# A change to a kernel

A Trainium2 kernel in raw Bass. Each change is traced through the code before it is run; then its result is given, and at the end why.

## The inputs

From the reference program:

~~~python
kernel_name = 'mk_conv_seq_d4_conv_nhwc768_r4_d43897'
~~~

The reference program's inputs, by name, type and shape:

~~~text
x: float32 [4, 16, 16, 192]
L0_conv_norm1_scale: float32 [192]
L0_conv_norm1_bias: float32 [192]
L0_conv_qkv_w: float32 [192, 576]
L0_conv_qkv_b: float32 [576]
L0_conv_rel_pos_h: float32 [27, 16]
L0_conv_rel_pos_w: float32 [27, 16]
L0_conv_proj_w: float32 [192, 192]
L0_conv_proj_b: float32 [192]
L0_conv_norm2_scale: float32 [192]
L0_conv_norm2_bias: float32 [192]
L0_conv_fc1_w: float32 [192, 768]
L0_conv_fc1_b: float32 [768]
L0_conv_fc2_w: float32 [768, 192]
L0_conv_fc2_b: float32 [192]
L1_conv_w1: float32 [8, 24, 24, 2]
L1_conv_b1: float32 [8, 24, 2]
L1_conv_w2: float32 [8, 24, 24, 2]
L1_conv_b2: float32 [8, 24, 2]
L2_conv_ln1_w: float32 [192]
L2_conv_ln1_b: float32 [192]
L2_conv_qkv_w: float32 [192, 576]
L2_conv_qkv_b: float32 [576]
L2_conv_proj_w: float32 [192, 192]
L2_conv_proj_b: float32 [192]
L2_conv_rel_pos_h: float32 [27, 16]
L2_conv_rel_pos_w: float32 [27, 16]
L2_conv_ln2_w: float32 [192]
L2_conv_ln2_b: float32 [192]
L2_conv_fc1_w: float32 [192, 768]
L2_conv_fc1_b: float32 [768]
L2_conv_fc2_w: float32 [768, 192]
L2_conv_fc2_b: float32 [192]
L3_conv_w1: float32 [2, 8, 24, 24]
L3_conv_b1: float32 [2, 8, 24]
L3_conv_w2: float32 [2, 8, 24, 24]
L3_conv_b2: float32 [2, 8, 24]
~~~

## The kernel

This version passes the check below. Parts that the changes do not touch are left out, as marked.

~~~python
from contextlib import ExitStack
import numpy as np
import concourse.bass as bass
from concourse import mybir
F32 = mybir.dt.float32
ALU = mybir.AluOpType
ACT = mybir.ActivationFunctionType
AX = mybir.AxisListType.X
IMAGES, SIDE, CH = 4, 16, 192
WIN = 14
EDGE = SIDE - WIN
PLACES = SIDE * SIDE
TOKENS = IMAGES * PLACES
TILES = TOKENS // 128
HALF = CH // 2
REST = CH - 128
QUART = CH // 4
SHIFT = 64 - QUART
PADDED = 2 * CH + 2 * SHIFT
HEADS, HD = 12, 16
SLOTS = HEADS // 4
GROUP = 2 * HD
CHUNKS = 3
HID = 4 * CH
HID_TILES = HID // 128
MAIN_KEYS = WIN * WIN
RIGHT = IMAGES * WIN * EDGE
LOW = IMAGES * EDGE * SIDE
MAX_ROW, ONE_ROW = 2 * WIN, GROUP - 1
EDGE_QUERIES = (RIGHT, LOW)
CORNER_PADS = EDGE * (WIN - EDGE)
EDGE_KEYS = (RIGHT + WIN * (WIN - EDGE), LOW + CORNER_PADS + (WIN - EDGE) * WIN)
CODED = 128 + CORNER_PADS
BIG = 1e30
HALF_COLS = SIDE // 2 + 1
MODES = SIDE * HALF_COLS
MCHUNK = MODES // 2
FULL = 128
LEFT = MODES - FULL
LEFT_AT = IMAGES * FULL
OUT_ORDER = (1, 3, 0, 2)
LAMBDA = 0.01
EPS = (1e-6, 1e-5)
SPECTRAL_LOADS = 13
WEIGHTS_MIXED = 9
PLACE = np.r_[0:HALF, CH - 1:HALF - 1:-1]
FOLD = HALF + 1
FOLDED = 1 + 3 * IMAGES
WARM_UPS = 3
V_STEP = 4 * GROUP + HD
V_BLOCK = (0, 4 * GROUP, 2 * V_STEP)
VALUE_HALF = (0, 1, 0)
def _places():
    h, w = np.divmod(np.arange(PLACES), SIDE)
    return h, w
def _keys(places, n):
    out = np.zeros((GROUP, n), np.float32)
    out[MAX_ROW] = 1.0
    for at in range(n):
        if at < len(places) and places[at] is not None:
            i, j = places[at]
            out[i, at] = out[WIN + j, at] = 4.0
        else:
            out[ONE_ROW, at] = -BIG
    return np.tile(out, (4, 1))
def _edge_places():
    right = [(b, r, w) for b in range(IMAGES) for r in range(WIN) for w in range(WIN, SIDE)]
    low = [(b, r, w) for b in range(IMAGES) for r in range(WIN, SIDE) for w in range(SIDE)]
    pads = ([(i, j) for i in range(WIN) for j in range(EDGE, WIN)],
            [(i, j) for i in range(EDGE) for j in range(EDGE, WIN)] + [(i, j) for i in range(EDGE, WIN) for j in range(WIN)])
    return (right, low), pads
def _edge_keys():
    real, pads = _edge_places()
    return np.stack([_keys([(r % WIN, w % WIN) for b, r, w in real[e]] + pads[e], 3 * 128) for e in range(2)], 1)
def _edge_codes():
    real, _ = _edge_places()
    asking, asked = np.zeros((2, 32, 2, 2, 128), np.float32), np.zeros((2, 32, 2, 2, CODED), np.float32)
    asking, asked = asking[0], asked[0]
    for kind in range(2):
        rows = HD * (1 - kind) + np.arange(2 * IMAGES)
        for e in range(2):
            for at, (b, r, w) in enumerate(real[e]):
                one = b + IMAGES * (e == 1 and w >= WIN)
                asking[rows[one], kind, e, at] = 1.0
                asked[rows, kind, e, at] = -BIG
                asked[rows[one], kind, e, at] = 0.0
        asked[rows[:IMAGES], kind, 1, LOW:LOW + CORNER_PADS] = -BIG
    return np.tile(asking, (4, 1, 1, 1)), np.tile(asked, (4, 1, 1, 1))
def _slot_columns():
    out = np.zeros((GROUP, 2 * SLOTS + 1), np.float32)
    for slot in range(SLOTS):
        rows = slice(HD, GROUP) if slot == 1 else slice(0, HD)
        out[rows, slot] = HD ** -0.5
        out[rows, SLOTS + slot] = 1.0
    out[ONE_ROW, 2 * SLOTS] = 1.0
    return np.tile(out, (4, 1))
def _group(half, r):
    at = HALF * half + QUART * r
    return slice(at, at + QUART)
def _read(r):
    return slice(SHIFT * (1 - r), SHIFT * (1 - r) + QUART)
def _by_modes(table, left):
    out = np.zeros((128, 2 + IMAGES, PLACES))
    out[:, 0:2] = table[:, :FULL].transpose(1, 0, 2)
    for b, rows in enumerate(left):
        for (part, k), (sign, src) in rows.items():
            at = LEFT * (IMAGES * part + k)
            out[at:at + LEFT, 2 + b] = sign * table[src, FULL:]
    return out
# ... lines 110 to 134 left out
    for half in range(2):
# ... lines 136 to 145 left out
        "chan_back": chan_back.reshape(128, 2, 2 * FOLD),
        "ident": np.eye(128),
        "slot_cols": _slot_columns(),
        "keys": _keys([(r, w) if r < WIN and w < WIN else None for r in range(SIDE) for w in range(SIDE)], PLACES),
        "edge_keys": _edge_keys(),
    }
    made["query_codes"], made["key_codes"] = _edge_codes()
    return {k: np.ascontiguousarray(v, np.float32) for k, v in made.items()}
PROJ = [("c", chunk, part, "dve" if chunk else "act") for part in range(2) for chunk in range(CHUNKS)]
PROJ += [("v", n, 0, "act") for n in range(IMAGES)] + [("v_edge", n, 0, "act") for n in range(2)]
PROJ += [("rel_w", n, 0, "act") for n in range(SIDE // 2)] + [("rel_h", n, 0, "dve") for n in range(SIDE // 2)]
def job_bank(j):
    return (4 + j) % 8
def taken_out(j):
    who = PROJ[j][3]
    return who, sum(p[3] == who for p in PROJ[:j + 1])
def produced(j):
    return sum(4 if p[0] in ("rel_h", "rel_w") else 1 for p in PROJ[:j + 1])
def job(kind, group, part):
    return [p[:3] for p in PROJ].index((kind, group, part))
RIGHT_WIN, LOW_WIN = IMAGES, IMAGES + 1
GROUPS = [(slot, b) for slot in range(2) for b in range(IMAGES)]
GROUPS += [(slot, b) for slot in range(SLOTS) for b in (RIGHT_WIN, LOW_WIN)]
GROUPS += [(SLOTS - 1, b) for b in range(IMAGES)]
N_GROUPS = len(GROUPS)
AHEAD = 2
P_RING = 2
M_RING = 3
OUT_AT = {b: GROUPS.index((SLOTS - 1, b)) + 1 for b in range(IMAGES)}
EDGES = [n for n, (_, b) in enumerate(GROUPS) if b >= IMAGES]
def queries(b):
    return MAIN_KEYS if b < IMAGES else EDGE_QUERIES[b - IMAGES]
def key_tiles(b):
    return 2 if b < IMAGES else 3
def parts(b):
    return 2 if b < IMAGES else 1
FIRST = 2
def in_pairs(h):
    return h >= 2 * FIRST
def scored(h):
    return 4 * (h + 1) if h < 2 * FIRST else 8 * FIRST + 2 * (h + 1 - 2 * FIRST)
def quarter(steps, q):
    return range(-(-steps * q // 4), -(-steps * (q + 1) // 4))
Y_EDGES, R_EDGES = 4, 4 + SLOTS
def edge_masked(n):
    return R_EDGES + 2 * n + 1
def edge_ready(n):
    return R_EDGES + 2 * n + 2
def out_bank(b):
    return b if b < 2 else 4 + b
def weighed_in(n):
    return {N_GROUPS - 3: 2, N_GROUPS - 2: 3, N_GROUPS - 1: 7}.get(n, 4)
def sums_turned(n):
    return 3 * n + 1
def inverted(n):
    return 3 * n + 2
def inverses_turned(n):
    return 3 * n + 3
def attended(n):
    return n + 1
def divided(n):
    return sum((1, 2, 0)[slot] for slot, _ in GROUPS[:n]) + 1
def max_landed(n):
    return n % M_RING, 16 * 4 * (n // M_RING + 1)
class Named:
    pass
def build(nc, t, out):
    ctx = ExitStack()
    with ctx:
        def sb(name, shape):
            return ctx.enter_context(nc.sbuf_tensor(name, shape, F32))
        def sem(name):
            return ctx.enter_context(nc.semaphore(name))
        m = Named()
        m.banks = ctx.enter_context(nc.psum_tensor("banks", [128, 8, 512], F32))
        m.bank = [m.banks[:, i] for i in range(8)]
        m.x_padded = sb("x_tok", [128, IMAGES, PADDED])
        m.x = m.x_padded[:, :, SHIFT:SHIFT + 2 * CH].rearrange("k b (t c) -> k b t c", t=2)
        m.xb = sb("x_plus_bias", [128, IMAGES, 2, CH])
        m.yT = sb("yT", [128, 2, TOKENS])
        m.xn = sb("normed", [128, TILES, CH])
        m.yEdge = sb("yT_edges", [128, 2, 2, 128])
        m.v = sb("v_and_ones", [128, TILES + 3, SLOTS * V_STEP])
        m.edgeQ = sb("edge_q", [128, SLOTS, 2, 128])
        m.edgeR = sb("edge_rel", [128, SLOTS, 2, 128])
        m.edgeK = sb("edge_k", [128, SLOTS, 2, 3 * 128])
        m.stats = sb("stats", [128, TILES, 6])
        m.meanvar = sb("meanvar", [128, TILES, 2])
        m.var, m.std, m.rstd = (sb(n, [128, TILES]) for n in ("var_eps", "std", "rstd"))
        m.negmax = sb("negmax", [128, 2, 32])
        m.negmaxT = sb("negmaxT", [128, M_RING, 32])
# ... lines 237 to 240 left out
        m.part = sb("divided_part", [128, 2, MAIN_KEYS])
# ... lines 242 to 245 left out
        def carve(base, at, rows, *dims):
            n = int(np.prod(dims))
            view = base[0:rows, at:at + n]
            names = "abcde"[:len(dims)]
            if len(dims) > 1:
                view = view.rearrange(f"p ({' '.join(names)}) -> p {' '.join(names)}",
                                      **{k: d for k, d in zip(names, dims)})
            return view, at + n
        m.q, at = carve(att, 0, 128, SLOTS, TOKENS)
        m.r, at = carve(att, at, 128, SLOTS, TOKENS)
        m.k, at = carve(att, at, 128, 2, TOKENS)
# ... lines 257 to 260 left out
        m.xf, at = carve(arena, 0, 128, 2, 2, IMAGES * MODES)
        m.o2, at = carve(arena, at, 128, 2, IMAGES, CH)
        m.o2_left, at = carve(arena, at, 128, CH)
        m.clip1, at = carve(arena, at, 128, 2, 2 * CH)
        m.o1, at = carve(arena, at, 128, 2, 2, IMAGES * MODES)
        m.mix, at = carve(arena, 0, 128, IMAGES, 2, 2, FOLD)
        m.ef, at = carve(arena, at, 128, 2, 2, 2, FOLD)
        m.hpart, at = carve(arena, at, 128, 2, 2 * MODES)
        m.z, at = carve(arena, at, 128, 2, IMAGES, MODES)
        m.an, at = carve(arena, at, 128, 2, IMAGES * MODES)
        m.ak, at = carve(arena, at, 128, 2, IMAGES * MODES)
        qflat = att
        m.o1n, at = carve(qflat, 0, 128, 2, 2, IMAGES * MODES)
        m.o2k, at = carve(qflat, at, 128, 2, IMAGES * MODES)
        m.s, at = carve(qflat, at, 128, 2, IMAGES * MODES)
        m.clip3, at = carve(qflat, at, 128, 2, IMAGES * MODES)
        m.hs, at = carve(qflat, at, 128, 2, IMAGES * MODES)
        m.hef, at = carve(qflat, at, 128, 2, 2, MODES)
        m.gb, at = carve(qflat, at, 128, 2, IMAGES, CH)
        m.gb_left, at = carve(qflat, at, 128, CH)
        m.folded, at = carve(qflat, at, 128, IMAGES, 2, 2, FOLD)
# ... lines 282 to 286 left out
        ATT = ("vecs", "qkv", "rel", "cols", "rows", "proj", "fc1", "fc2")
# ... lines 288 to 308 left out
        spare_set, ones_set, v_ones_set = sem("spare_set"), sem("ones_set"), sem("v_ones_set")
# ... lines 310 to 313 left out
        def stage(name, takers="act dve"):
            s = Named()
            s.pe = sem(f"{name}_pe")
            s.act = sem(f"{name}_act") if "act" in takers else None
            s.dve = sem(f"{name}_dve") if "dve" in takers else None
            return s
        def attention_sems(l):
            s = Named()
            s.loaded = {n: sem(f"{n}{l}_loaded") for n in ("vecs", "qkv", "rel", "rows", "late")}
            s.proj_in, s.out_proj = stage(f"proj_in{l}"), stage(f"out_proj{l}", "dve")
            s.fc1, s.fc2 = stage(f"fc1{l}", "act"), stage(f"fc2{l}", "dve")
            s.ln = []
            for k in range(2):
                n = stage(f"ln{l}_{k}")
                n.stats, n.mean, n.var, n.std, n.rstd, n.done = (sem(f"ln{l}_{k}_{q}") for q in ("stats", "mean", "var", "std", "rstd", "done"))
                s.ln.append(n)
            s.bias_scaled, s.bias_added = sem(f"bias_scaled{l}"), sem(f"bias_added{l}")
            s.k_moved, s.edge_inputs = sem(f"k_moved{l}"), sem(f"edge_inputs{l}")
            s.scores, s.max, s.maxT = sem(f"scores{l}"), sem(f"max{l}"), sem(f"maxT{l}")
            s.max_rows = [sem(f"max_rows{l}_{n}") for n in range(M_RING)]
            s.turned = [sem(f"turned{l}_{pair}") for pair in range(2)]
            s.probs, s.pv = sem(f"probs{l}"), sem(f"pv{l}")
            s.pv_out, s.inverted, s.weighed = sem(f"pv_out{l}"), sem(f"inverted{l}"), sem(f"weighed{l}")
            s.divided = sem(f"divided{l}")
            return s
        A = [attention_sems(0), attention_sems(1)]
        S1 = Named()
# ... lines 341 to 349 left out
        def raster(ap):
            return ap.rearrange("k (b r w) -> k b r w", b=IMAGES, r=SIDE)
        def inner(ap):
            return raster(ap)[:, :, 0:WIN, 0:WIN]
        def window(ap, e):
            return raster(ap)[:, :, 0:WIN, WIN:SIDE] if e == 0 else raster(ap)[:, :, WIN:SIDE, :]
        def as_window(ap, e):
            n = EDGE_QUERIES[e]
            return ap[:, 0:n].rearrange("k (b r w) -> k b r w", b=IMAGES, r=WIN if e == 0 else EDGE)
        def by_columns(ap):
            return ap.rearrange("k (b w r) -> k b w r", b=2, r=SIDE)
        def row(j):
            return slice(GROUP * j, GROUP * (j + 1))
        def queries_of(slot, b, j):
            if b < IMAGES:
                return inner(m.q[row(j), slot])[:, b], inner(m.r[row(j), slot])[:, b]
            n, e = queries(b), b - IMAGES
            return m.edgeQ[row(j), slot, e, 0:n], m.edgeR[row(j), slot, e, 0:n]
        def keys_of(slot, b, j, tile):
            if b < IMAGES:
                at = PLACES * b + 128 * tile
                return m.k[row(j), slot // 2, at:at + 128], c["keys"][row(j), 128 * tile:128 * (tile + 1)]
            at, e = slice(128 * tile, 128 * (tile + 1)), b - IMAGES
            return m.edgeK[row(j), slot, e, at], c["edge_keys"][row(j), e, at]
        def values_of(slot, b, j, tile):
            at = 2 * b + tile if b < IMAGES else TILES + b - IMAGES if tile == 0 else TILES + 2
            lo = V_BLOCK[slot] + GROUP * j
            return m.v[:, at, lo:lo + GROUP]
        def v_part(slot, half, tiles=slice(None), rows=slice(None)):
            heads = m.v[rows, tiles, V_BLOCK[slot]:V_BLOCK[slot] + 4 * GROUP].rearrange("k t (h c) -> k t h c", c=GROUP)
            return heads[:, :, :, HD * half:HD * (half + 1)]
        def v_values(tile, rows=slice(None)):
            wide = m.v[rows, tile, 0:SLOTS * V_STEP].rearrange("k (s n) -> k s n", s=SLOTS)
            return wide[:, :, 0:4 * GROUP].rearrange("k s (h c) -> k s h c", c=GROUP)[:, :, :, 0:HD]
        def channels(padded, b, tile, half):
            at = CH * tile + HALF * half
            return padded[:, b, at:at + 128]
        def wait_for(eng, st, who, n):
            eng.wait_ge(st.act if who == "act" else st.dve, n)
# ... lines 389 to 391 left out
        def split(ap, b):
            return ap[..., FULL * b:FULL * (b + 1)], ap[..., LEFT_AT + LEFT * b:LEFT_AT + LEFT * (b + 1)]
        block = ctx.enter_context(nc.Block())
        @block.sync
        def _(sp):
# ... lines 397 to 400 left out
            def load(l, name, s):
                sp.dma_start(w[l][name][:], t[f"{name}{l}"]).then_inc(s, 16)
# ... lines 403 to 423 left out
            for l in range(2):
                s = A[l]
                if l == 1:
                    sp.wait_ge(A[0].proj_in.pe, produced(len(PROJ) - 1))
                    load(1, "qkv", s.loaded["qkv"])
                    load(1, "rel", s.loaded["rel"])
# ... lines 430 to 437 left out
                if l == 0:
                    sp.wait_ge(s.loaded["qkv"], 16)
                    load_late()
                else:
                    sp.wait_ge(S1.inv.pe, IMAGES)
                    sp.dma_start(c["space_back"][:], t["space_back"]).then_inc(space_back_loaded, 16)
                wait_for(sp, s.proj_in, *taken_out(job("c", 2, 1)))
                for j in range(4):
                    sp.dma_start(m.k[GROUP * j:GROUP * j + HD, 1], m.k[GROUP * j + HD:GROUP * (j + 1), 1]).then_inc(s.k_moved, 16)
                sp.wait_ge(s.edge_inputs, R_EDGES)
                for n, (slot, b) in enumerate(GROUPS):
                    sp.wait_ge(s.maxT, n + 1)
                    for block in range(4):
                        lo, src = 32 * block, m.negmaxT[:, n % M_RING, :]
                        if b >= IMAGES:
                            dst, src = m.edgeR[MAX_ROW::GROUP, slot, b - IMAGES, lo:lo + 32], src[lo:lo + 4]
                        else:
                            dst = m.r[MAX_ROW::GROUP, slot, PLACES * b:PLACES * (b + 1)].rearrange("j (a q) -> j a q", a=2)[:, :, lo:lo + 32]
                            src = src[lo:lo + 8]
# ... lines 457 to 461 left out
                sp.wait_ge(S3.inv.dve, n + 1)
                sp.dma_start(out_dram[b], m.xb[:, b]).then_inc(stored, 16)
            sp.wait_ge(stored, 16 * IMAGES)
        @block.gpsimd
        def _(pool):
            pool.memset(m.v[:, TILES:TILES + 3, :], 0.0).then_inc(v_ones_set, 1)
            pool.wait_ge(v_ones_set, 1)
            for slot in range(SLOTS):
                pool.memset(v_part(slot, 1 - VALUE_HALF[slot]), 1.0).then_inc(v_ones_set, 1)
            def attention(l, x_ready):
                s, wl = A[l], w[l]
                pool.wait_ge(s.ln[0].act, 2)
                pool.wait_ge(s.ln[0].dve, 2)
                for half in range(2):
                    for e in range(2):
                        pool.tensor_copy(as_window(m.yEdge[:, half, e], e), window(m.yT[:, half], e)).then_inc(s.edge_inputs, 1)
                pool.wait_ge(s.proj_in.dve, taken_out(job("rel_h", SIDE // 2 - 1, 0))[1])
                for slot in range(SLOTS):
                    pool.tensor_copy(as_window(m.edgeR[:, slot, 0], 0), window(m.r[:, slot], 0)).then_inc(s.edge_inputs, 1)
                pool.wait_ge(s.loaded["vecs"], 16 * 2)
                pool.wait_ge(ident_loaded, 16 * 2)
                pool.wait_ge(edges_loaded, 16 * 3)
                def edge(n):
                    slot, b = GROUPS[EDGES[n]]
                    e = b - IMAGES
# ... lines 487 to 490 left out
                    if slot == 2:
                        pool.wait_ge(s.k_moved, 16 * 4)
                    pool.tensor_scalar(as_window(m.edgeK[:, slot, e], e), window(m.k[:, slot // 2], e),
                                       c["slot_cols"][:, SLOTS + slot:SLOTS + slot + 1], None, ALU.mult).then_inc(s.edge_inputs, 1)
                    bias = wl["vecs"][:, 13 + slot:14 + slot]
                    pool.tensor_scalar(m.edgeK[:, slot, e, real:CODED], c["key_codes"][:, kind, e, real:CODED], bias, None, ALU.add)
                    pool.tensor_copy(m.edgeK[:, slot, e, CODED:], bias.broadcast_to([128, 3 * 128 - CODED]))
                    pool.wait_ge(s.edge_inputs, edge_masked(n))
                    pool.tensor_tensor(m.edgeK[:, slot, e, 0:real], m.edgeK[:, slot, e, 0:real], c["key_codes"][:, kind, e, 0:real], ALU.add)\
                        .then_inc(s.edge_inputs, 1)
                def divide(n):
                    slot, b = GROUPS[n]
# ... lines 503 to 531 left out
                        pool.tensor_tensor(m.xb[:, b], m.x[:, b], wl["rows"][:, 0:1].broadcast_to([128, 2, CH]), ALU.add)\
# ... lines 533 to 536 left out
                    pool.tensor_tensor(m.xb[:, b], m.x[:, b], wl["rows"][:, 1:2].broadcast_to([128, 2, CH]), ALU.add)\
# ... lines 538 to 565 left out
        def _(pe):
            mm = nc.tensor.matmul
            def turn_norm(ln, bank0, g):
                for i in range(4):
                    pe.wait_ge(ln.done, 4 * g + i + 1)
                    for half in range(2):
                        last = nc.tensor.transpose(m.bank[bank0 + 2 * g + half][:, 128 * i:128 * (i + 1)],
                                                   m.xn[:, 4 * g + i, REST * half:REST * half + 128], c["ident"][:])
                        if i == 3:
                            last.then_inc(ln.pe, 1)
            def out_project(s, wl, b):
                pe.wait_ge(s.weighed, attended(OUT_AT[b] - 1))
                for tile in range(2):
                    for part in range(2):
                        at = PLACES * b + 128 * tile
                        last = mm(m.bank[out_bank(b)][:, CH * tile:CH * (tile + 1)], m.oT[:, part, at:at + 128], wl["proj"][:, part],
                                  start=part == 0, stop=part == 1)
                last.then_inc(s.out_proj.pe, 1)
            def rest_rows(n):
                return slice(REST, 128) if n % 2 == 0 else slice(0, REST)
            def open_bank(s, j):
                if j >= 8:
                    wait_for(pe, s.proj_in, *taken_out(j - 8))
                return m.bank[job_bank(j)]
            def project(l, first, last):
                s, wl = A[l], w[l]
                for short in (False, True):
                    for j in range(first, last):
                        kind, g, part, _ = PROJ[j]
                        bank = m.bank[job_bank(j)] if short else open_bank(s, j)
                        rows = rest_rows(j) if short else slice(0, 128)
                        if kind == "c":
                            if not short and g == 0:
                                if part == 1:
                                    turn_norm(s.ln[0], 0, 1)
                                pe.wait_ge(s.ln[0].act, part + 1)
                                pe.wait_ge(s.ln[0].dve, part + 1)
                            half = (j + short) % 2
                            ins = mm(bank[:, :], wl["qkv"][rows, half, 128 * g:128 * (g + 1)], m.yT[rows, half, 512 * part:512 * (part + 1)],
                                     start=not short, stop=short)
                        elif kind == "v_edge":
                            if not short and g == 0:
                                pe.wait_ge(s.edge_inputs, Y_EDGES)
                            n, half = EDGE_QUERIES[g], (j + short) % 2
                            ins = mm(bank[0:n, 0:CH], m.yEdge[rows, half, g, 0:n], wl["qkv"][rows, half, 2 * CH:3 * CH],
                                     start=not short, stop=short)
                        if short:
                            ins.then_inc(s.proj_in.pe, 1)
            def project_values(l):
                s, wl = A[l], w[l]
                first = job("v", 0, 0)
                for j in range(first, first + IMAGES):
                    bank = open_bank(s, j)
                    for tile in range(2):
                        at = 128 * (2 * (j - first) + tile)
                        mm(bank[:, CH * tile:CH * (tile + 1)], m.yT[:, j % 2, at:at + 128], wl["qkv"][:, j % 2, 2 * CH:3 * CH],
                           start=tile == 0, stop=False, skip_group_check=True)
                for pair in range(first, first + IMAGES, 2):
                    for tile in range(2):
                        for j in (pair, pair + 1):
                            rows, at = rest_rows(j), 128 * (2 * (j - first) + tile)
                            ins = mm(m.bank[job_bank(j)][:, CH * tile:CH * (tile + 1)], m.yT[rows, 1 - j % 2, at:at + 128],
                                     wl["qkv"][rows, 1 - j % 2, 2 * CH:3 * CH], start=False, stop=True, skip_group_check=True)
                            if tile == 1:
                                ins.then_inc(s.proj_in.pe, 1)
            def relate(l, j):
                s, wl = A[l], w[l]
                kind, g, _, _ = PROJ[j]
                bank = open_bank(s, j)
                if g == 0 and kind == "rel_w":
                    pe.wait_ge(s.loaded["rel"], 16)
                    for chunk in (0, 2):
                        wait_for(pe, s.proj_in, *taken_out(job("c", chunk, 1)))
                for n in range(2):
                    at = 2 * g + n
                    for quad in range(4):
                        q = (m.q if kind == "rel_h" else m.qw)[row(quad)].rearrange("k s (b r w) -> k s b r w", b=IMAGES, r=SIDE)
                        ins = mm(bank[row(quad), 192 * n:192 * (n + 1)], wl["rel"][row(quad), 0 if kind == "rel_h" else 1, at % WIN],
                                 q[:, :, :, at], start=True, stop=True)
                        if n == 1:
                            ins.then_inc(s.proj_in.pe, 1)
            def score(l, h, steps):
                s = A[l]
# ... lines 649 to 651 left out
                if 0 in steps:
                    if h == 0:
                        wait_for(pe, s.proj_in, *taken_out(job("rel_h", SIDE // 2 - 1, 0)))
                        wait_for(pe, s.proj_in, *taken_out(job("rel_w", SIDE // 2 - 1, 0)))
                        pe.wait_ge(att_loaded, 16)
                    elif h >= 2:
                        pe.wait_ge(s.max, h - 1)
                    if slot == SLOTS - 1:
                        pe.wait_ge(s.k_moved, 16 * 4)
                    if b >= IMAGES:
                        pe.wait_ge(edges_loaded, 16 * 3)
                        pe.wait_ge(s.edge_inputs, edge_ready(EDGES.index(n)))
                for step in steps:
                    with_rel = step % 2
                    for j in heads:
# ... lines 667 to 682 left out
                        if step == steps_of(h) - 1:
                            ins.then_inc(s.scores, 1)
            def steps_of(h):
                return 2 * parts(GROUPS[h // 2][1]) if in_pairs(h) else 2
            def turn(l, n, pair, steps):
# ... lines 688 to 691 left out
                if 0 in steps:
# ... lines 693 to 698 left out
                    if n >= 2:
                        pe.wait_ge(s.pv_out, min(n - 1, N_GROUPS - 3))
                    at, landed = max_landed(n)
                    pe.wait_ge(s.max_rows[at], landed)
# ... lines 703 to 709 left out
            def weigh(l, n):
                s = A[l]
                slot, b = GROUPS[n]
                if weighed_in(n) == 4:
                    pe.wait_ge(s.probs, 4 * (n + 1) + 1)
                else:
                    pe.wait_ge(s.probs, 4 * (n + 1))
                    pe.wait_ge(s.max, 2 * N_GROUPS)
                cols, tiles = queries(b), key_tiles(b)
                for tile in range(tiles):
                    for j in range(4):
                        last = mm(m.bank[weighed_in(n)][row(j), 0:cols], values_of(slot, b, j, tile), m.probsT[:, n % P_RING, j, cols * tile:cols * (tile + 1)],
                                  start=tile == 0, stop=tile == tiles - 1)
                        if tile == tiles - 1:
                            last.then_inc(s.pv, 1)
            def attention(l):
                s, wl = A[l], w[l]
                if l == 0:
                    pe.wait_ge(ones_set, 1)
                    for _ in range(WARM_UPS):
                        mm(m.bank[7][:, 0:2 * MAIN_KEYS], m.probsT[:, 0, 0, 0:128], m.probsT[:, 0, 0, :], start=True, stop=True)
                    pe.wait_ge(ident_loaded, 16 * 2)
                    turn_norm(s.ln[0], 0, 0)
                pe.wait_ge(s.loaded["qkv"], 16)
                project(l, 0, 2 * CHUNKS)
                project_values(l)
                project(l, job("v_edge", 0, 0), job("v_edge", 1, 0) + 1)
                for j in range(job("rel_w", 0, 0), len(PROJ)):
                    relate(l, j)
                for h in range(2 * FIRST + 1):
                    score(l, h, range(steps_of(h)))
                pe.wait_ge(s.loaded["late"], 16 * 3)
                pe.wait_ge(s.loaded["vecs"], 16 * 2)
                pe.wait_ge(s.max, 2 * FIRST)
                for part in range(2):
                    last = mm(m.bank[7][:, 0:CH], wl["vecs"][:, 16 + part:17 + part].broadcast_to([128, 128]), wl["proj"][:, part],
                              start=part == 0, stop=part == 1)
                last.then_inc(s.out_proj.pe, 1)
                pe.wait_ge(v_ones_set, 1 + SLOTS)
                wait_for(pe, s.proj_in, *taken_out(job("v_edge", 1, 0)))
                for n in range(N_GROUPS):
                    steps = 2 * key_tiles(GROUPS[n][1])
                    if n + AHEAD < N_GROUPS:
                        h = 2 * (n + AHEAD) + 1
                        for q in range(4):
                            turn(l, n, 0, quarter(steps, q))
                            score(l, h, quarter(steps_of(h), q))
                        for q in range(4):
                            turn(l, n, 1, quarter(steps, q))
# ... lines 759 to 774 left out
                out_project(s, wl, IMAGES - 1)
                def fc1(j, short):
                    g, hid = divmod(j, HID_TILES)
                    if not short:
# ... lines 779 to 788 left out
                    if short:
                        ins.then_inc(s.fc1.pe, 1)
                for first in range(0, 2 * HID_TILES, 4):
                    if first == 4:
# ... lines 793 to 850 left out
                def inverse(b):
                    pe.wait_ge(S1.mlp2.dve, 1 + max(S1_MLP2.index(b), S1_MLP2.index(IMAGES)))
                    for tile in range(2):
                        for n, (row, o2) in enumerate(((0, m.o2[:, 0, b]), (1, m.o2[:, 1, b]), (2 + b, m.o2_left[:, :]))):
                            last = mm(m.bank[4 + b][:, CH * tile:CH * (tile + 1)], c["inverse"][:, row, 128 * tile:128 * (tile + 1)], o2,
                                      start=n == 0, stop=n == 2)
                    last.then_inc(S1.inv.pe, 1)
# ... lines 858 to 958 left out
        def _(act):
            run = nc.scalar.activation
            def load_table(func, at=0):
                run(m.spare[:, at:at + 1], m.spare[:, 3:4], func)
            def root(ln, g):
                act.wait_ge(ln.var, g + 1)
                run(m.std[:, 4 * g:4 * g + 4], m.var[:, 4 * g:4 * g + 4], ACT.Sqrt).then_inc(ln.std, 1)
            def take_norm(wl, ln, bank0, col, g):
                act.wait_ge(ln.pe, 2 * g + 1)
                run(m.yT[:, 0, 512 * g:512 * (g + 1)], m.bank[bank0 + 2 * g][:, :], ACT.Identity,
                    scale=wl["vecs"][:, col:col + 1], bias=wl["vecs"][:, col + 2:col + 3]).then_inc(ln.act, 1)
            def attention(l):
                s, wl = A[l], w[l]
# ... lines 972 to 978 left out
                for j, (kind, g, part, who) in enumerate(PROJ):
                    if who != "act":
                        continue
                    act.wait_ge(s.proj_in.pe, produced(j))
                    bank = m.bank[job_bank(j)]
                    if kind == "c":
# ... lines 985 to 987 left out
                            run(m.q[:, slot, cols], bank[:, :], ACT.Identity, scale=by[0], bias=by[1])
                            ins = run(by_columns(m.qw[:, slot, cols]), bank[:, :].rearrange("k (b r w) -> k b w r", b=2, r=SIDE), ACT.Identity,
                                      scale=by[0], bias=by[1])
                    elif kind == "rel_w":
                        ins = run(m.r[:, :, :].rearrange("k s (n w) -> k w (s n)", w=SIDE)[:, 2 * g:2 * g + 2],
                                  bank[:, 0:2 * 192].rearrange("k (w n) -> k w n", w=2), ACT.Identity, bias=c["slot_cols"][:, 2 * SLOTS:2 * SLOTS + 1])
                    elif kind == "v":
                        for tile in range(2):
                            ins = run(v_values(2 * g + tile), bank[:, CH * tile:CH * (tile + 1)].rearrange("k (s h c) -> k s h c", s=SLOTS, c=HD), ACT.Copy)
                    else:
                        if l == 0:
                            act.wait_ge(v_ones_set, 1 + SLOTS)
                        n = EDGE_QUERIES[g]
                        ins = run(v_values(TILES + g, slice(0, n)), bank[0:n, 0:CH].rearrange("k (s h c) -> k s h c", s=SLOTS, c=HD), ACT.Copy)
                    ins.then_inc(s.proj_in.act, 1)
                    if j == job("rel_w", SIDE // 2 - 1, 0):
                        load_table(ACT.Exp)
                def take_weighed(n):
                    cols = queries(GROUPS[n][1])
                    act.wait_ge(s.pv, 4 * (n + 1))
                    if n >= 2:
                        act.wait_ge(s.weighed, attended(n - 2))
                    run(m.o[:, n % 2, 0:cols], m.bank[weighed_in(n)][:, 0:cols], ACT.Copy).then_inc(s.pv_out, 1)
                for n, (slot, b) in enumerate(GROUPS):
                    cols = queries(b) * key_tiles(b)
                    for pair in range(2):
# ... lines 1014 to 1016 left out
                        for j in (2 * pair, 2 * pair + 1):
                            run(m.probsT[:, n % P_RING, j, 0:cols], m.bank[4 + j][:, 0:cols], ACT.Exp).then_inc(s.probs, 1)
                        if n > 0 and pair == 0:
                            take_weighed(n - 1)
# ... lines 1021 to 1033 left out
            def spectral1():
                for j in range(0, 8, 2):
# ... lines 1036 to 1039 left out
                    run(full, src[:, :, 0:FULL], ACT.Copy, scale=1.0 / SIDE)
                    run(left, src[:, :, FULL:MODES], ACT.Copy, scale=1.0 / SIDE).then_inc(S1.fwd.act, 1)
                for j in range(0, 8, 2):
                    g, half = j // 4, j // 2 % 2
# ... lines 1044 to 1047 left out
            def spectral3():
# ... lines 1049 to 1052 left out
                act.wait_ge(S3.fwd.pe, 1)
                run(m.hpart[0:FOLD, 0, :], m.bank[0][0:FOLD, 0:2 * MODES], ACT.Copy).then_inc(S3.fwd.act, 1)
                for mix in range(2):
                    act.wait_ge(S3.fwd.pe, 3 + mix)
                    run(m.z[0:FOLD, :, 2 * mix], m.bank[2 + mix][0:FOLD, 0:2 * MODES].rearrange("k (a n) -> k a n", a=2), ACT.Copy)\
                        .then_inc(S3.fwd.act, 1)
                for g in range(2):
                    act.wait_ge(S3.chan.pe, 2 * g + 1)
                    run(m.ak[:, 0, 2 * MODES * g:2 * MODES * (g + 1)], m.bank[4 + 2 * g][:, 0:2 * MODES], ACT.Copy).then_inc(S3.chan.act, 1)
                for j in range(0, 8, 2):
                    half, g = j // 4, j // 2 % 2
# ... lines 1064 to 1072 left out
                def unfold(mix):
                    act.wait_ge(S3.back.pe, 3 + mix)
                    for part in range(2):
                        dst, src = m.gb[:, part, 2 * mix], m.bank[6 + mix][:, FOLD * part:FOLD * (part + 1)]
                        run(dst[:, 0:HALF], src[:, even], ACT.Copy)
                        ins = run(dst[:, HALF:CH], src[:, odd], ACT.Copy, scale=-1.0 if part else 1.0)
                    ins.then_inc(S3.back.act, 1)
                act.wait_ge(S3.back.pe, 1)
                run(m.hpart[:, 0, 0:2 * FOLD], m.bank[4][:, 0:2 * FOLD], ACT.Copy).then_inc(S3.back.act, 1)
                unfold(0)
                act.wait_ge(S3.back.pe, 5)
                run(m.gb_left[:, 0:HALF], m.bank[0][:, even], ACT.Copy)
                run(m.gb_left[:, HALF:CH], m.bank[0][:, odd], ACT.Identity, scale=f3.b[:, 8:9], bias=f3.b[:, 9:10]).then_inc(S3.back.act, 1)
                unfold(1)
            act.wait_ge(spare_set, 1)
# ... lines 1088 to 1092 left out
        def _(dve):
            def take_stats(ln, b):
                for tile in range(2):
                    dve.bn_stats(m.stats[:, 2 * b + tile], m.x[:, b, tile]).then_inc(ln.stats, 1)
            def normalise(wl, ln, x_ready, eps, bank0, col, meanwhile=None, taken=0):
                def take_norm(g):
                    dve.wait_ge(ln.pe, 2 * g + 2)
                    dve.tensor_scalar(m.yT[:, 1, 512 * g:512 * (g + 1)], m.bank[bank0 + 2 * g + 1][:, :],
                                      wl["vecs"][:, col + 1:col + 2], wl["vecs"][:, col + 3:col + 4], ALU.mult, ALU.add).then_inc(ln.dve, 1)
                for g in range(2):
                    for b in (2 * g, 2 * g + 1):
# ... lines 1104 to 1124 left out
                def first_input(b):
                    x_ready(b)
                    if b == 2:
                        dve.wait_ge(s.loaded["vecs"], 16 * 2)
                        dve.wait_ge(ident_loaded, 16 * 2)
                        dve.tensor_tensor(m.q_bias[:, l], wl["vecs"][:, 4:7], c["slot_cols"][:, 0:SLOTS], ALU.mult).then_inc(s.bias_scaled, 1)
                        dve.wait_ge(s.bias_scaled, 1)
                def add_output(b):
                    dve.wait_ge(s.out_proj.pe, b + 2)
                    dve.wait_ge(s.bias_added, b + 1)
                    dve.tensor_tensor(m.x[:, b], m.bank[out_bank(b)][:, 0:2 * CH].rearrange("k (t c) -> k t c", t=2), m.xb[:, b], ALU.add)\
                       .then_inc(s.out_proj.dve, 1)
                    dve.wait_ge(s.out_proj.dve, b + 1)
# ... lines 1138 to 1201 left out
                dve.tensor_tensor(wl["rows"][:, 0], m.bank[7][:, 0:CH], wl["rows"][:, 0], ALU.add).then_inc(s.bias_scaled, 1)
# ... lines 1203 to 1239 left out
            def shrink(j):
                b = S1_MLP2[j]
                dve.wait_ge(S1.mlp2.pe, j + 1)
                cols = 2 * CH if b < IMAGES else CH
                bank, clip = m.bank[S1_MLP2_BANK[j]][:, 0:cols], m.clip1[:, j % 2, 0:cols]
                dve.tensor_scalar(clip, bank, -LAMBDA, LAMBDA, ALU.max, ALU.min).then_inc(S1.clipped, 1)
                dve.wait_ge(S1.clipped, j + 1)
                if b < IMAGES:
                    dve.tensor_tensor(m.o2[:, :, b], bank.rearrange("k (a n) -> k a n", a=2), clip.rearrange("k (a n) -> k a n", a=2),
                                      ALU.subtract).then_inc(S1.mlp2.dve, 1)
                else:
                    dve.tensor_tensor(m.o2_left[:, :], bank, clip, ALU.subtract).then_inc(S1.mlp2.dve, 1)
            def add_inverse(b):
                dve.wait_ge(S1.inv.pe, b + 1)
                dve.tensor_tensor(m.x[:, b], m.bank[4 + b][:, 0:2 * CH].rearrange("k (t c) -> k t c", t=2), m.x[:, b], ALU.add)\
                   .then_inc(S1.inv.dve, 1)
                dve.wait_ge(S1.inv.dve, b + 1)
            def fold(b):
                if b == 0:
                    dve.memset(m.folded[:, :, :, 1, 0::HALF], 0.0).then_inc(S3.folded, 1)
                dve.wait_ge(A[1].fc2.dve, b + 1)
                near, far = m.x[:, b, :, 1:HALF], m.x[:, b, :, HALF:CH - 1]
                dve.tensor_tensor(m.folded[:, b, :, 0, 1:HALF], near, far, ALU.add).then_inc(S3.folded, 1)
                dve.tensor_tensor(m.folded[:, b, :, 1, 1:HALF], near, far, ALU.subtract).then_inc(S3.folded, 1)
                dve.tensor_copy(m.folded[:, b, :, 0, 0::HALF], m.x[:, b, :, 0::CH - 1]).then_inc(S3.folded, 1)
# ... lines 1265 to 1336 left out
def _split(v):
    return np.stack([v[:128], v[REST:]], 1)
def _placed(blocks):
    out = blocks[[0, 1, 2, 3, 7, 6, 5, 4]]
    out[4:] = out[4:, ::-1]
    if out.ndim > 2:
        out[4:] = out[4:, :, ::-1]
    return out
def _pair(blocks, half, r, at=0):
    n = blocks.shape[-1]
    out = np.zeros((64, 64), blocks.dtype)
    for i in range(2):
        out[at + n * i:at + n * (i + 1), n * i:n * (i + 1)] = blocks[4 * half + 2 * r + i]
    return out
def _column(v, half, r):
    return np.pad(v.reshape(CH)[_group(half, r)], (0, 64 - QUART))
def _laid_out(a):
    out = {"x": a["x"][..., PLACE]}
    names = [("norm1_scale", "norm1_bias", "norm2_scale", "norm2_bias"), ("ln1_w", "ln1_b", "ln2_w", "ln2_b")]
    for l, (layer, (s1, b1, s2, b2)) in enumerate(zip(("L0_conv_", "L2_conv_"), names)):
# ... lines 1357 to 1359 left out
        for at, v in ((0, g(s1)), (2, g(b1)), (9, g(s2)), (11, g(b2))):
# ... lines 1361 to 1364 left out
        for at, v in zip((4, 7, 6), chunks(qb, kb)):
# ... lines 1366 to 1377 left out
        out[f"rel{l}"] = np.tile(rel.reshape(GROUP, 2, WIN, GROUP), (4, 1, 1, 1))
# ... lines 1379 to 1396 left out
    for half, r in both:
# ... lines 1398 to 1412 left out
def kernel(**inputs):
# ... lines 1414 to 1419 left out
    for name, a in laid.items():
        a = np.ascontiguousarray(a)
        arrays[f"in_{name}"] = a
        args[name] = nc.dram_tensor(f"in_{name}", a.shape, mybir.dt.from_np(a.dtype), kind="ExternalInput").ap()
    out = nc.dram_tensor("out", (IMAGES, SIDE, SIDE, CH), F32, kind="ExternalOutput").ap()
# ... lines 1425 to 1428 left out
~~~

## The check

Each version is built for the chip and then run in the instruction-level simulator with its race detector on. The run must end, and the outputs must be finite and agree with the reference within bounds. A version can fail by a data race, a semaphore race, a deadlock, NaN or inf, wrong values, a read of memory that it has not written, or a refusal by the build. The simulator fills memory that was never written with NaN and refuses most reads of bytes that still belong to an earlier tile.

## Change 1, to the kernel above

~~~diff
--- before.py
+++ after.py
@@ -152,7 +152,7 @@
     made["query_codes"], made["key_codes"] = _edge_codes()
     return {k: np.ascontiguousarray(v, np.float32) for k, v in made.items()}
 PROJ = [("c", chunk, part, "dve" if chunk else "act") for part in range(2) for chunk in range(CHUNKS)]
-PROJ += [("v", n, 0, "act") for n in range(IMAGES)] + [("v_edge", n, 0, "act") for n in range(2)]
+PROJ += [("v", n, 0, "act") for n in range(IMAGES)]
 PROJ += [("rel_w", n, 0, "act") for n in range(SIDE // 2)] + [("rel_h", n, 0, "dve") for n in range(SIDE // 2)]
 def job_bank(j):
     return (4 + j) % 8
@@ -186,7 +186,8 @@
     return 4 * (h + 1) if h < 2 * FIRST else 8 * FIRST + 2 * (h + 1 - 2 * FIRST)
 def quarter(steps, q):
     return range(-(-steps * q // 4), -(-steps * (q + 1) // 4))
-Y_EDGES, R_EDGES = 4, 4 + SLOTS
+R_EDGES = SLOTS
+EDGE_ROWS = 5 * IMAGES
 def edge_masked(n):
     return R_EDGES + 2 * n + 1
 def edge_ready(n):
@@ -224,7 +225,6 @@
         m.xb = sb("x_plus_bias", [128, IMAGES, 2, CH])
         m.yT = sb("yT", [128, 2, TOKENS])
         m.xn = sb("normed", [128, TILES, CH])
-        m.yEdge = sb("yT_edges", [128, 2, 2, 128])
         m.v = sb("v_and_ones", [128, TILES + 3, SLOTS * V_STEP])
         m.edgeQ = sb("edge_q", [128, SLOTS, 2, 128])
         m.edgeR = sb("edge_rel", [128, SLOTS, 2, 128])
@@ -328,7 +328,7 @@
                 n.stats, n.mean, n.var, n.std, n.rstd, n.done = (sem(f"ln{l}_{k}_{q}") for q in ("stats", "mean", "var", "std", "rstd", "done"))
                 s.ln.append(n)
             s.bias_scaled, s.bias_added = sem(f"bias_scaled{l}"), sem(f"bias_added{l}")
-            s.k_moved, s.edge_inputs = sem(f"k_moved{l}"), sem(f"edge_inputs{l}")
+            s.k_moved, s.v_moved, s.edge_inputs = sem(f"k_moved{l}"), sem(f"v_moved{l}"), sem(f"edge_inputs{l}")
             s.scores, s.max, s.maxT = sem(f"scores{l}"), sem(f"max{l}"), sem(f"maxT{l}")
             s.max_rows = [sem(f"max_rows{l}_{n}") for n in range(M_RING)]
             s.turned = [sem(f"turned{l}_{pair}") for pair in range(2)]
@@ -444,6 +444,18 @@
                 wait_for(sp, s.proj_in, *taken_out(job("c", 2, 1)))
                 for j in range(4):
                     sp.dma_start(m.k[GROUP * j:GROUP * j + HD, 1], m.k[GROUP * j + HD:GROUP * (j + 1), 1]).then_inc(s.k_moved, 16)
+                if l == 0:
+                    sp.wait_ge(v_ones_set, 3 + SLOTS)
+                wait_for(sp, s.proj_in, *taken_out(job("v", IMAGES - 1, 0)))
+                for b in range(IMAGES):
+                    for tile in range(2):
+                        rows = min(WIN - 8 * tile, 8)
+                        for col in range(EDGE):
+                            to, at = EDGE * (WIN * b + 8 * tile) + col, WIN + col
+                            sp.dma_start(m.v[to:to + EDGE * (rows - 1) + 1:EDGE, TILES], m.v[at:at + SIDE * (rows - 1) + 1:SIDE, 2 * b + tile])\
+                              .then_inc(s.v_moved, 16)
+                    low = EDGE * SIDE
+                    sp.dma_start(m.v[low * b:low * (b + 1), TILES + 1], m.v[128 - low:128, 2 * b + 1]).then_inc(s.v_moved, 16)
                 sp.wait_ge(s.edge_inputs, R_EDGES)
                 for n, (slot, b) in enumerate(GROUPS):
                     sp.wait_ge(s.maxT, n + 1)
@@ -468,13 +480,10 @@
             pool.wait_ge(v_ones_set, 1)
             for slot in range(SLOTS):
                 pool.memset(v_part(slot, 1 - VALUE_HALF[slot]), 1.0).then_inc(v_ones_set, 1)
+            pool.memset(m.v[:, 0:TILES, 8 * GROUP:2 * V_STEP], 0.0).then_inc(v_ones_set, 1)
+            pool.memset(m.v[:, 0:TILES, 2 * V_STEP + 4 * GROUP:], 0.0).then_inc(v_ones_set, 1)
             def attention(l, x_ready):
                 s, wl = A[l], w[l]
-                pool.wait_ge(s.ln[0].act, 2)
-                pool.wait_ge(s.ln[0].dve, 2)
-                for half in range(2):
-                    for e in range(2):
-                        pool.tensor_copy(as_window(m.yEdge[:, half, e], e), window(m.yT[:, half], e)).then_inc(s.edge_inputs, 1)
                 pool.wait_ge(s.proj_in.dve, taken_out(job("rel_h", SIDE // 2 - 1, 0))[1])
                 for slot in range(SLOTS):
                     pool.tensor_copy(as_window(m.edgeR[:, slot, 0], 0), window(m.r[:, slot], 0)).then_inc(s.edge_inputs, 1)
@@ -587,27 +596,21 @@
                 if j >= 8:
                     wait_for(pe, s.proj_in, *taken_out(j - 8))
                 return m.bank[job_bank(j)]
-            def project(l, first, last):
+            def project(l):
                 s, wl = A[l], w[l]
-                for short in (False, True):
-                    for j in range(first, last):
+                for short, jobs in ((False, range(CHUNKS)), (True, range(2)), (False, range(CHUNKS, 2 * CHUNKS)), (True, range(2, 2 * CHUNKS))):
+                    if short and 0 in jobs:
+                        turn_norm(s.ln[0], 0, 1)
+                    for j in jobs:
                         kind, g, part, _ = PROJ[j]
                         bank = m.bank[job_bank(j)] if short else open_bank(s, j)
                         rows = rest_rows(j) if short else slice(0, 128)
                         if kind == "c":
                             if not short and g == 0:
-                                if part == 1:
-                                    turn_norm(s.ln[0], 0, 1)
                                 pe.wait_ge(s.ln[0].act, part + 1)
                                 pe.wait_ge(s.ln[0].dve, part + 1)
                             half = (j + short) % 2
                             ins = mm(bank[:, :], wl["qkv"][rows, half, 128 * g:128 * (g + 1)], m.yT[rows, half, 512 * part:512 * (part + 1)],
-                                     start=not short, stop=short)
-                        elif kind == "v_edge":
-                            if not short and g == 0:
-                                pe.wait_ge(s.edge_inputs, Y_EDGES)
-                            n, half = EDGE_QUERIES[g], (j + short) % 2
-                            ins = mm(bank[0:n, 0:CH], m.yEdge[rows, half, g, 0:n], wl["qkv"][rows, half, 2 * CH:3 * CH],
                                      start=not short, stop=short)
                         if short:
                             ins.then_inc(s.proj_in.pe, 1)
@@ -716,6 +719,8 @@
                     pe.wait_ge(s.probs, 4 * (n + 1))
                     pe.wait_ge(s.max, 2 * N_GROUPS)
                 cols, tiles = queries(b), key_tiles(b)
+                if b >= IMAGES:
+                    pe.wait_ge(s.v_moved, 16 * EDGE_ROWS)
                 for tile in range(tiles):
                     for j in range(4):
                         last = mm(m.bank[weighed_in(n)][row(j), 0:cols], values_of(slot, b, j, tile), m.probsT[:, n % P_RING, j, cols * tile:cols * (tile + 1)],
@@ -731,9 +736,8 @@
                     pe.wait_ge(ident_loaded, 16 * 2)
                     turn_norm(s.ln[0], 0, 0)
                 pe.wait_ge(s.loaded["qkv"], 16)
-                project(l, 0, 2 * CHUNKS)
+                project(l)
                 project_values(l)
-                project(l, job("v_edge", 0, 0), job("v_edge", 1, 0) + 1)
                 for j in range(job("rel_w", 0, 0), len(PROJ)):
                     relate(l, j)
                 for h in range(2 * FIRST + 1):
@@ -746,7 +750,7 @@
                               start=part == 0, stop=part == 1)
                 last.then_inc(s.out_proj.pe, 1)
                 pe.wait_ge(v_ones_set, 1 + SLOTS)
-                wait_for(pe, s.proj_in, *taken_out(job("v_edge", 1, 0)))
+                wait_for(pe, s.proj_in, *taken_out(job("v", IMAGES - 1, 0)))
                 for n in range(N_GROUPS):
                     steps = 2 * key_tiles(GROUPS[n][1])
                     if n + AHEAD < N_GROUPS:
@@ -994,11 +998,6 @@
                     elif kind == "v":
                         for tile in range(2):
                             ins = run(v_values(2 * g + tile), bank[:, CH * tile:CH * (tile + 1)].rearrange("k (s h c) -> k s h c", s=SLOTS, c=HD), ACT.Copy)
-                    else:
-                        if l == 0:
-                            act.wait_ge(v_ones_set, 1 + SLOTS)
-                        n = EDGE_QUERIES[g]
-                        ins = run(v_values(TILES + g, slice(0, n)), bank[0:n, 0:CH].rearrange("k (s h c) -> k s h c", s=SLOTS, c=HD), ACT.Copy)
                     ins.then_inc(s.proj_in.act, 1)
                     if j == job("rel_w", SIDE // 2 - 1, 0):
                         load_table(ACT.Exp)
~~~

### Trace

1. The hunks, in order.
- `PROJ` loses two "v_edge" jobs: 28 entries become 26, and `rel_w` starts at job 10.
- `Y_EDGES` goes, `R_EDGES` becomes `SLOTS` = 3, and `EDGE_ROWS` = 20 is new.
- The SBUF tensor `yEdge` is removed.
- Semaphore `v_moved` is added per layer.
- Sync gains 20 DMAs per layer, from `m.v` tiles 0 to 7 into tiles 8 and 9, behind waits on `v_ones_set` and `proj_in.act`.
- Pool gains two memsets of `m.v` columns, and loses the `yEdge` copies with the waits on `ln[0].act` and `ln[0].dve`.
- `project` is reordered and loses its v_edge branch and the wait on `Y_EDGES`.
- `weigh` waits on `v_moved` for edge groups.
- PE's wait on v_edge becomes one on the last "v" job.
- ACT loses the v_edge branch and its wait on `v_ones_set`.

2. Do the DMAs put the right token in the right partition? The consumer order is `right = [(b, r, w) ...]`, so token (b, r, w) sits at 2·(14b + r) + (w − 14).
- First trip, b=0, tile=0, col=0: rows = min(14, 8) = 8, destination 0:15:2, source 14:127:16. These are rows 0 to 7 at w=14, 8 partitions on each side.
- Middle trip, b=1, tile=1, col=0: rows = 6, to = 2·(14+8) = 44, destination 44:55:2, source 14:95:16 of tile 3, which is rows 8 to 13.
- Last trip, b=3, tile=1, col=1: to = 2·50+1 = 101, destination 101:112:2, source 15:96:16 of tile 7.

The highest destination is 111, and `RIGHT` = 4·14·2 = 112. For the low window, low = 32: source 96:128 of tile 2b+1 is rows 14 and 15, destination 32b to 32b+31 of tile 9. That matches `low` in (b, r, w) order, and `LOW` = 128. The mapping is exact and the destinations do not overlap.

3. Are those access patterns legal for a DMA? Partition steps of 2 and 16 lie in dim 0, and the later dim is 432 contiguous elements of one row. The Trainium skill, on the DMA engines, says that the DGE takes the partition from dim 0 only and that later dims must stay within the row. They do. All bounds end at or below 128.

4. Is every copied byte written? `V_STEP` = 144, so a row has 432 columns, and `V_BLOCK` = 0, 128, 288.
- `v_values` writes 144s + 32h + 0..15: slot 0 gives 0, 32, 64, 96; slot 1 gives 144, 176, 208, 240; slot 2 gives 288 onward.
- The ones fill 16 + 32h in slot 0, 128 + 32h in slot 1 and 304 + 32h in slot 2.
- Together these cover 0 to 255 and 288 to 415.
- The gaps are 256 to 287 and 416 to 431. The first new memset spans 8·32 = 256 to 288, the second 288+128 = 416 to the end, both on tiles 0 to 7.

Every source byte has a writer, and the new memsets touch no column that ACT writes.

5. Do the DMA's waits cover these writers? The increments of `v_ones_set` are 1, then 3 in the loop, then 2: a total of 6, and `3 + SLOTS` is 6. That also covers the zeroing and the ones of the destination tiles. `taken_out(job("v", 3, 0))` counts act jobs 0, 3, 6, 7, 8, 9, which gives ("act", 6). ACT increments once per job, on the last of its instructions, in queue order. In layer 1 the ones and the gaps are unchanged and Sync already met the 6. The reads are closed by `sp.wait_ge(v_ones_set, 3 + SLOTS)` and the wait after it.

6. PE still waits for `1 + SLOTS` = 4 on a semaphore that now reaches 6. Could a later memset supply one of the four? All six come from Pool in its strict FIFO; core-to-core skew affects partitions within an instruction, while the semaphore counts completed instructions. The last two memsets touch columns that `values_of` never reads (lo + 32 ends at 128, 256 or 416). The 4 still means zeros plus three ones blocks.

7. `weigh` for an edge group waits for 16·20 = 320. The DMAs per layer are 4·(2·2+1) = 20, so only the full total meets it, on a semaphore private to the layer. Main groups read tiles 0 to 7 only. Tile 10, used by key tiles 1 and 2 of the edges, is still Pool's. Pads in partitions 112 to 127 of tile 8 keep zero values and ones, as the DMAs stop at 111.

8. Reuse across layers. Could layer 1's DMA overwrite tile 8 while layer 0 still reads it, or ACT overwrite a source still being copied? PE passes `v_moved` of layer 0 before its edge groups, and matmuls complete in program order. Layer 1's `proj_in.pe` follows on PE, ACT waits for it before writing values, and Sync waits for ACT. Both hazards are ordered by that chain.

9. The new `project` order: full 0,1,2; `turn_norm` into banks 2 and 3; short 0,1; full 3,4,5; short 2,3,4,5. The increments come in the order 0 to 5, so `produced(j)` remains j+1 for them. Banks are 4,5,6,7,0,1, one per job, so no job's first matmul clears the bits of another's open group. The second half of job 0 or 1 uses `part` = 0 columns, covered by the wait for 1 made at job 0. Job 3 still waits for 2 on both `ln` semaphores before banks 0 and 1 are overwritten. Successive short matmuls on different row tiles go to different banks. No two of them meet in one bank.

10. Does the earlier `turn_norm` cause a cycle? It stands right after full 0,1,2, where the removed lines had it on reaching job 3. Its `ln.done` comes from the normalisation on DVE, whose printed waits are on `ln.pe`, which PE has served for g=0. Parts of `normalise` are left out; the printed order asks for nothing new before it.

11. Shifted jobs. The v jobs are 6 to 9 in banks 2,3,4,5, and jobs 8 and 9 wait for jobs 0 and 1, whose short halves are issued. `rel_w` 10 to 17 starts in bank 6 behind job 2, job 14 in bank 2 behind job 6, and `rel_h` ends at 25 in bank 5. `score` at h=0 waits for all rel jobs, so the changed last bank does not matter to it. `produced`, `taken_out` and `job` all derive from `PROJ`.

12. `edge_inputs` loses four increments and `R_EDGES` loses four. Three `edgeR` copies give 3, then two per edge: `edge_masked(0)` = 4, `edge_ready(0)` = 5, and the printed increments in `edge` agree. Part of `edge` is left out. The removed Pool waits are covered by the stronger wait on every `rel_h` take.

13. Can Sync's new waits starve something behind them? Behind them are the max-row DMAs, needed only after scores. The v values need PE's projections, the qkv load issued earlier, and takes of jobs 0 and 1; Pool's six memsets depend on nothing later. No cycle. Two semaphores are added to about 50 per layer; SBUF shrinks.

14. Nothing found stands as a fault. The riskiest new access is the DMA read of whole 432-column rows, which includes gaps never written before; the two memsets and the wait for 6 close it. Remaining doubt lies in left-out lines. The version is expected to pass.

Verdict before the run: it passes the check (chance of passing: 88 in 100).

### Result

The version passed the check. It also gave the right result on a Trainium2 chip.

## Why change 1 passed

A near version read memory that it had not written, or went out of bounds:

~~~text
RuntimeError: Attempt to read data for sbuf tensor v_and_ones (id: 10) accessed memory that's partially uninitialized
~~~

From that version to this one:

~~~diff
--- before.py
+++ after.py
@@ -446,5 +446,5 @@
                     sp.dma_start(m.k[GROUP * j:GROUP * j + HD, 1], m.k[GROUP * j + HD:GROUP * (j + 1), 1]).then_inc(s.k_moved, 16)
                 if l == 0:
-                    sp.wait_ge(v_ones_set, 1 + SLOTS)
+                    sp.wait_ge(v_ones_set, 3 + SLOTS)
                 wait_for(sp, s.proj_in, *taken_out(job("v", IMAGES - 1, 0)))
                 for b in range(IMAGES):
@@ -481,4 +481,6 @@
             for slot in range(SLOTS):
                 pool.memset(v_part(slot, 1 - VALUE_HALF[slot]), 1.0).then_inc(v_ones_set, 1)
+            pool.memset(m.v[:, 0:TILES, 8 * GROUP:2 * V_STEP], 0.0).then_inc(v_ones_set, 1)
+            pool.memset(m.v[:, 0:TILES, 2 * V_STEP + 4 * GROUP:], 0.0).then_inc(v_ones_set, 1)
             def attention(l, x_ready):
                 s, wl = A[l], w[l]
~~~

The riskiest access is the new Sync DMA reading whole rows of `m.v`. `V_STEP` is 144, so a row holds 432 columns. In tiles 0 to 7 the ACT copies through `v_values` and the ones memsets through `v_part` fill 0 to 255 and 288 to 415. That leaves 256 to 287 and 416 to 431, while `pool.memset(m.v[:, TILES:TILES + 3, :], 0.0)` zeroes only the last three tiles.

The two memsets `m.v[:, 0:TILES, 8 * GROUP:2 * V_STEP]` and `m.v[:, 0:TILES, 2 * V_STEP + 4 * GROUP:]` fill exactly those gaps. `sp.wait_ge(v_ones_set, 3 + SLOTS)` asks for 6, and 1 + 3 + 2 = 6, so all memsets have completed before the read.

The near version lacks both memsets and waits for 4. Its message names `v_and_ones` as partially uninitialized, not the instruction; likely the row DMA. `values_of` stops at 128, 256 or 416, so no weighing matmul reads the gaps. The rule comes from the check and the message: a copied byte must have been written, even one nobody uses. On a chip the near version would probably only move unused bytes; not run.

The trace in hindsight. The forecast was right. Step 4 decided it, with step 5: the gaps 256 to 287 and 416 to 431 are what the near version lacked, and the wait for 6 orders their memsets before the DMA. Recounted and sound: 20 DMAs giving 320, highest right-edge destination 111 (tile 8), act count 6, the banks of jobs 0 to 5, `edge_ready(0)` = 5. Step 10 rested partly on left-out lines of `normalise`, step 12 on those of `edge`; the pass settles both doubts for the simulator, and the right result on the chip shows no harm there.

To carry over. When a change replaces column-wise writes with a DMA of whole rows, list every column of the source row and its writer, padding between blocks included, and check that the wait counts all those writers.
